# A change to a kernel

A Trainium2 kernel in raw Bass. Each change is traced through the code before it is run; then its result is given, and at the end why.

## The inputs

From the reference program:

~~~python
kernel_name = 'mk_xattn_ffn_d1_seqx_r4_7d5f06'
~~~

The reference program's inputs, by name, type and shape:

~~~text
x: float32 [32, 256, 256]
ctx_1024: float32 [32, 256, 256]
mask_BxS2_bf0: bool [32, 256]
L0_xattn_Wq: float32 [256, 1024]
L0_xattn_Wk: float32 [256, 1024]
L0_xattn_Wv: float32 [256, 1024]
L0_xattn_Wo: float32 [1024, 256]
L0_xattn_bo: float32 [256]
L0_ffn_router_w: float32 [32, 256]
L0_ffn_router_b: float32 [32]
L0_ffn_weights1: float32 [32, 256, 64]
L0_ffn_bias1: float32 [32, 64]
L0_ffn_weights2: float32 [32, 64, 256]
L0_ffn_bias2: float32 [32, 256]
~~~

## The kernel

This version passes the check below. Parts that the changes do not touch are left out, as marked.

~~~python
import numpy as np
import concourse.bass as bass
import concourse.mybir as mybir
from contextlib import ExitStack
F32 = mybir.dt.float32
F32R = mybir.dt.float32r
BF16 = mybir.dt.bfloat16
I32 = mybir.dt.int32
U32 = mybir.dt.uint32
U8 = mybir.dt.uint8
ALU = mybir.AluOpType
ACT = mybir.ActivationFunctionType
AX = mybir.AxisListType
NB = 32
NS = 256
NE = 32
NT = 95
ROW = 260
FMAX = float(np.finfo(np.float32).max)
MASKED = FMAX / 2
LP = 2
LO = 3
NX, NY = 12, 8
def ev_router(b):
    return 8 * (b + 2) - 1 if b < NB - 1 else NS + 2
def ev_rank(b):
    return 8 * (b + 2) + 1 if b < NB - 1 else NS + 3
def xattn_moe(nc, ctxT, x, mask, wq, wk, wv, wo, bo, rwT, rb, w1, b1T, w2a, kf, ki, out):
    es = ExitStack()
    sems = {}
    def sem(name):
        if name not in sems:
            sems[name] = es.enter_context(nc.semaphore(name))
        return sems[name]
    def sb(name, shape, d=F32):
        return es.enter_context(nc.sbuf_tensor(name, shape, d))
    XS = nc.dram_tensor("xs_tiles", (96 * 128, ROW), F32, kind="Internal").ap()
    UD = nc.dram_tensor("u_rows", (NB, 256), F32, kind="Internal").ap()
    with es:
# ... lines 40 to 44 left out
        STG = sb("STG", [128, 8192])
        W2 = STG
        B1 = sb("B1", [64, NE])
        RW = sb("RW", [128, 2, NE])
        RB = sb("RB", [128, 2 * NE])
        BO = sb("BO", [128, 256])
        KF = sb("KF", [128, 672])
        KI = sb("KI", [128, 64], I32)
        IDN, CMK, IOE = KF[:, 0:128], KF[:, 128:512], KF[:, 512:544]
        LT, ON = sb("LT", [128, 128], BF16), sb("ON", [128, 128], BF16)
        MHALF = sb("MHALF", [128, 2])
        CT = sb("CT", [128, 2, 256])
        X = [sb(f"X{k}", [128, 2, 256]) for k in range(2)]
        XN = sb("XN", [128, 2, 256])
        st1, mv1 = sb("st1", [128, 2, 6]), sb("mv1", [128, 2, 2])
        st2 = sb("st2", [128, 2, 6])
        xTh = [sb(f"xTh{k}", [128, 2, 256], F32R) for k in range(2)]
        xTl = [sb(f"xTl{k}", [128, 2, 256], F32R) for k in range(2)]
        cTh = [sb(f"cTh{k}", [128, 2, 256], F32R) for k in range(2)]
        cTl = [sb(f"cTl{k}", [128, 2, 256], F32R) for k in range(2)]
        VV = sb("VV", [128, 4096])
        V = [VV[:, 2048 * k:2048 * k + 2048].rearrange("p (n c) -> p n c", n=2) for k in range(2)]
        MU = [sb(f"MU{k}", [128, 256], U8) for k in range(2)]
        KB = sb("KB", [128, 256])
        MB = [sb(f"MB{k}", [128, 384]) for k in range(2)]
        UB = sb("UB", [128, 256])
        XB = [sb(f"XB{k}", [128, 2, 256]) for k in range(2)]
        DA = [sb(f"DA{k}", [128, 2]) for k in range(2)]
        XR = [sb(f"XR{k}", [128, 2, ROW]) for k in range(2)]
        X2 = sb("X2", [128, 2, 256])
        X2T = sb("X2T", [128, 2, 256])
        QKA = [sb(f"QKA{k}", [128, 512], F32R) for k in range(2)]
        QKB = [sb(f"QKB{k}", [128, 512], F32R) for k in range(2)]
        KLA = [sb(f"KLA{k}", [128, 256], F32R) for k in range(2)]
        KLB = [sb(f"KLB{k}", [128, 256], F32R) for k in range(2)]
        QK = (QKA, QKB)
        KL = (KLA, KLB)
        P = [sb(f"P{k}", [128, 2, 384]) for k in range(2)]
        PT = [sb(f"PT{k}", [128, 2, 384]) for k in range(2)]
        BI = [sb(f"BI{k}", [128, 4]) for k in range(2)]
        SU = [sb(f"SU{k}", [128, 4]) for k in range(2)]
        RC = [sb(f"RC{k}", [128, 4]) for k in range(2)]
        OTh = [sb(f"OTh{k}", [128, 256], F32R) for k in range(2)]
        OTl = [sb(f"OTl{k}", [128, 256], F32R) for k in range(2)]
        LG = sb("LG", [128, 2, NE])
        M8 = sb("M8", [128, 2, 8])
        I8 = sb("I8", [128, 2, 8], U32)
        IXF = sb("IXF", [128, 2])
        OH = sb("OH", [128, 2, NE])
        OHB = sb("OHB", [128, 2, NE], BF16)
        CU = [sb(f"CU{k}", [128, NE], BF16) for k in range(3)]
        RK = sb("RK", [128, 96])
        CAP, OFF1 = sb("CAP", [128, NE]), sb("OFF1", [128, NE])
        ra, rb_, rd, rg, ro, rf = (sb(f"r{k}", [128, NE]) for k in range(6))
        NTL = sb("NTL", [128, 1])
        ZE = sb("ZE", [128, NE])
        SEL = sb("SEL", [128, 2, NE])
        SLF = sb("SLF", [128, 2])
        SLI = [sb(f"SLI{k}", [128, 2], I32) for k in range(2)]
        MF = sb("MF", [1, NB], U8)
        MFm = sb("MFm", [1, 1])
        FLG = sb("FLG", [1, 1], I32)
        EI = sb("EI", [1, NT], I32)
        ps = [es.enter_context(nc.psum_tensor(f"ps{k}", [128, 512], F32)) for k in range(8)]
        SBK, TBK = ps[0:2], ps[2:4]
        PVB, QKK, OUTB, MI = ps[4], ps[5], ps[6], ps[7]
        def cut(w, size):
            flat = w if len(w.shape) == 2 else w[:, :, :].rearrange("p a b -> p (a b)")
            return [flat[:, size * k:size * (k + 1)] for k in range(flat.shape[1] // size)]
        TXR = cut(VV[:, 0:ROW * NX], ROW)
        TW1 = cut(VV[:, ROW * NX:ROW * NX + 768], 128)
        TX2, TXT, THT = cut(P[0], 256), cut(P[1], 256), cut(PT[0], 128)[0:3]
        TY = (cut(PT[1], 256) + cut(X[0], 256) + cut(X[1], 256) + cut(CT, 256))[0:NY]
        waited = {}
        def W(e, name, val):
            key = (id(e), name)
            if val > 0 and waited.get(key, 0) < val:
                waited[key] = val
                e.wait_ge(sem(name), val)
        def chain(e, first=None):
            last = [first]
            def link(name, counts, fn, alone=False):
                if last[0] is not None and not alone:
                    W(e, *last[0])
                fn().then_inc(sem(name), 1)
                counts[name] = counts.get(name, 0) + 1
                last[0] = (name, counts[name])
            return link
        def merge(main, fill):
            r, k = [], 0
            for i, m in enumerate(main):
                r.append(m)
                while k < len(fill) and k * len(main) < (i + 1) * len(fill):
                    r.append(fill[k])
                    k += 1
            return r + fill[k:]
        QI = ((0, 256), (256, 384))
        with nc.Block() as block:
            @block.sync
            def _(e):
                def load_x(b):
                    W(e, "g_xb", b - 1)
                    e.dma_start(X[b % 2][:, :, :], x[b].rearrange("(n p) c -> p n c", p=128)).then_inc(sem(f"l_x{b % 2}"), 16)
                def load_c(b):
                    W(e, "v_c", b)
                    e.dma_start(CT[:, :, :], ctxT[b].rearrange("(k p) t -> p k t", p=128)).then_inc(sem("l_c"), 16)
                def load_m(b):
                    W(e, "g_kb", b - 1)
                    e.dma_start(MU[b % 2][:, :], mask[b].partition_broadcast(128)).then_inc(sem(f"l_m{b % 2}"), 16)
                def load_u(b):
                    W(e, "g_xb", b)
                    e.dma_start(UB[:, :], UD[b].partition_broadcast(128)).then_inc(sem("l_ub"), 16)
# ... lines 157 to 172 left out
                W(e, "g_z", 1)
                e.dma_start(UD[:, :], X2[0:NB, 0, :]).then_inc(sem("l_u"), 16)
                W(e, "l_u", 16)
                W(e, "v_flag", 1)
                with e.If(e.value_load(FLG[0:1, 0:1]) > 0):
                    for b in range(NB):
                        if b > 1:
                            e.wait_ge(sem("u_red"), b - 1)
                        e.dma_start(PT[b % 2][:, :, 0:256], ctxT[b].rearrange("(k p) t -> p k t", p=128)).then_inc(sem(f"u_l{b % 2}"), 16)
                    e.wait_ge(sem("u_cp"), 2)
                    e.dma_start(UD[:, :], XB[1][0:NB, 1, :]).then_inc(sem("u_st"), 16)
# ... lines 184 to 190 left out
                for q in range(4):
                    e.dma_start(XS.rearrange("(n p) c -> p n c", p=128)[:, 24 * q:24 * q + 24, :],
                                XR[1][:, 0:1, :].to_broadcast([128, 24, ROW])).then_inc(sem("l_pre"), 16)
                def dup(t):
                    for h in range(2):
                        a, z = (slice(0, 64), slice(64, 128))[::1 - 2 * h]
                        W(e, "a_q", 2 * t + h + 1)
                        e.dma_start(QK[h][t % 2][z, 256:512].bitcast(F32), QK[h][t % 2][a, 256:512].bitcast(F32)).then_inc(sem(f"l_d{t % 2}"), 16)
# ... lines 199 to 223 left out
            def _(e):
                def mm(out_, l, r, start, stop=False):
                    return e.matmul(out_, l, r, start=start, stop=stop, skip_group_check=True)
                def mm3(out_, lh, ll, rh, rl, start, stop):
                    mm(out_, lh, rh, start)
                    mm(out_, lh, rl, False)
                    return mm(out_, ll, rh, False, stop)
                def score(t, h, it, part):
                    q, m = QK[h][t % 2], (QK[h][t % 2], KL[h][t % 2])[part]
                    a, z = QI[it]
                    c0 = 256 * (1 - part)
                    i = mm(SBK[h][:, a:z], q[:, 128 * (1 - it):128 * (2 - it)], m[:, c0:c0 + z - a], part == 0, part == 1)
                    if it == 1 and part == 1:
                        i.then_inc(sem("p_s"), 1)
                def tr(t, h, j):
                    a = (128, 256, 0)[j]
                    i = e.transpose(TBK[h][:, a:a + 128], P[t % 2][:, h, 128 * j:128 * j + 128], IDN)
                    if j == 2:
                        i.then_inc(sem("p_t"), 1)
                def scores(t):
                    s, v = t < NS, t >= 1
# ... lines 245 to 263 left out
                def qk(t):
                    b, p = t // 8, t % 8
                    W(e, "v_q", t)
                    W(e, "v_x", b + 1)
                    for k in range(2):
                        w = slice(128 * p, 128 * p + 128)
                        mm3(QKK[:, 0:256], Wqh[:, k, w], Wql[:, k, w], xTh[b % 2][:, k, :], xTl[b % 2][:, k, :], k == 0, k == 1)
                    W(e, "v_c", b + 1)
                    for k in range(2):
                        i = mm3(QKK[:, 256:512], Wkh[:, k, w], Wkl[:, k, w], cTh[b % 2][:, k, :], cTl[b % 2][:, k, :], k == 0, k == 1)
                    i.then_inc(sem("p_qk"), 1)
                def pv(u):
                    b, p = u // 8, u % 8
                    W(e, "a_v", 4 * (b + 1))
                    W(e, "a_t", u + 1)
                    W(e, "v_t", u + 1)
                    W(e, "v_o", u)
                    for j in range(2):
                        for h in range(2):
                            c = 128 * p + 64 * h
                            i = mm(PVB[64 * h:64 * h + 64, 128 * j:256], V[b % 2][:, j, c:c + 64],
                                   PT[u % 2][:, h, 256 * j:256 + 128 * j], j == 0, j == 1)
                    return i
                def router(b):
                    W(e, "a_x2", b + 1)
                    W(e, "l_r", 64)
                    for n in range(2):
                        for k in range(2):
                            i = mm(PVB[:, 256 + 32 * n:288 + 32 * n], X2T[:, k, 128 * n:128 * n + 128], RW[:, k, :], k == 0, k == 1)
                    return i
                def rank(b):
                    W(e, "v_oh", b + 1)
                    for n in range(3):
                        o = PVB[:, 320 + 32 * n:352 + 32 * n]
                        i = mm(o, ON[:, :], CU[(2 * b + n) % 3][:, :], True, n == 2)
                        if n < 2:
                            i = mm(o, LT[:, :], OHB[:, n, :], False, True)
                    return i
                def outp(u):
                    b, p = u // 8, u % 8
                    W(e, "v_o", u + 1)
                    if p == 0:
                        W(e, "v_x1", b)
                    for n in range(2):
                        i = mm3(OUTB[:, 256 * n:256 * n + 256], OTh[u % 2][:, 128 * n:128 * n + 128],
                                OTl[u % 2][:, 128 * n:128 * n + 128], Woh[:, p, :], Wol[:, p, :], p == 0 and n == 0, p == 7)
                    i.then_inc(sem("p_o"), 1)
                def four(dst, src):
                    for k in range(2):
                        for n in range(2):
                            i = e.transpose(dst[:, 256 * k + 128 * n:256 * k + 128 * n + 128], src[:, n, 128 * k:128 * k + 128], IDN)
                    return i
                def tx(b):
                    W(e, "v_xn", b + 1)
                    W(e, "a_x2", b - 2)
                    W(e, "a_v", 4 * b)
                    four(MI, XN).then_inc(sem("p_x"), 1)
                def vproj(b, g):
                    n, half = g // 2, g % 2
                    W(e, "v_c", b + 1)
                    W(e, "v_x", b + 1)
                    W(e, "a_v", 4 * b + g)
                    for k in range(2):
                        w = slice(512 * half, 512 * half + 512)
                        tok = slice(128 * n, 128 * n + 128)
                        i = mm3(MI[:, :], cTh[b % 2][:, k, tok], cTl[b % 2][:, k, tok], Wvh[:, k, w], Wvl[:, k, w], k == 0, k == 1)
                    i.then_inc(sem("p_v"), 1)
                def tx2(b):
                    W(e, "v_x2", b + 1)
                    W(e, "a_v", 4 * min(b + 3, NB))
                    four(MI, X2).then_inc(sem("p_x2"), 1)
                W(e, "l_k", 16)
                tx(0)
                W(e, "v_w", 2)
                qk(0)
# ... lines 339 to 376 left out
                        i.then_inc(sem("p_pv"), 1)
# ... lines 378 to 386 left out
                router(NB - 1).then_inc(sem("p_pv"), 1)
                rank(NB - 1).then_inc(sem("p_pv"), 1)
# ... lines 389 to 395 left out
                for k in range(NT + 2):
                    if k < NT:
# ... lines 398 to 401 left out
                        i.then_inc(sem("p_tx"), 1)
                    if 1 <= k <= NT:
                        m = k - 1
                        W(e, "a_tx", m + 1)
# ... lines 406 to 419 left out
            def _(e):
                def exps(t, h):
                    for it in range(2):
                        a, z = QI[it]
                        c = 2 * h + it
                        W(e, "v_m", 4 * t + 2 * h + 2)
                        W(e, "p_t", 2 * (t - 2) + h + 1)
                        e.activation(P[t % 2][:, h, a:z], SBK[h][:, a:z], ACT.Exp, bias=BI[t % 2][:, c:c + 1], scale=-1.0,
                                     accum_out=SU[t % 2][:, c:c + 1]).then_inc(sem("a_e"), 1)
                def ev_t(u):
                    W(e, "p_t", 2 * u + 1)
                    W(e, "p_pv", u - 1)
                    e.copy(PT[u % 2][:, 0, :], TBK[0][:, 0:384]).then_inc(sem("a_t"), 1)
                def ev_q(t):
                    W(e, "p_qk", t + 1)
                    e.copy(QKA[t % 2][0:64, :], QKK[0:64, :]).then_inc(sem("a_q"), 1)
                    e.copy(QKB[t % 2][64:128, :], QKK[64:128, :]).then_inc(sem("a_q"), 1)
                def ev_o(u):
                    W(e, "p_pv", u + 1)
                    W(e, "p_o", u - 1)
                    e.copy(OTh[u % 2][:, :], PVB[:, 0:256]).then_inc(sem("a_o"), 1)
                def ev_x(b):
                    W(e, "p_x", b + 1)
                    e.copy(xTh[b % 2][:, :, :].rearrange("p a b -> p (a b)"), MI[:, :]).then_inc(sem("a_x"), 1)
                def ev_c(b):
                    W(e, "l_c", 16 * (b + 1))
                    W(e, "p_qk", 8 * (b - 1))
                    W(e, "p_v", 4 * (b - 1))
                    e.copy(cTh[b % 2][:, :, :], CT[:, :, :]).then_inc(sem("a_c"), 1)
                def ev_v(b, g):
                    W(e, "p_v", 4 * b + g + 1)
                    W(e, "p_pv", 8 * (b - 1))
                    e.copy(V[b % 2][:, g // 2, 512 * (g % 2):512 * (g % 2) + 512], MI[:, :]).then_inc(sem("a_v"), 1)
                def ev_x2(b):
                    W(e, "p_x2", b + 1)
                    e.copy(X2T[:, :, :].rearrange("p a b -> p (a b)"), MI[:, :]).then_inc(sem("a_x2"), 1)
                def hi_w(k):
                    W(e, f"l_w{k}", 16)
                    e.copy((Wqh, Wkh, Wvh, Woh)[k][:, :, :].rearrange("p a b -> p (a b)"), STG[:, 2048 * k:2048 * k + 2048]).then_inc(sem("a_w"), 1)
                hi_w(0)
                hi_w(1)
# ... lines 461 to 467 left out
                    ev_v(0, g)
                for t in range(NS + 8):
                    b, p = t // 8, t % 8
                    if t < NS:
                        exps(t, 0)
                        exps(t, 1)
                    if 0 <= t - 1 < NS:
                        ev_t(t - 1)
                    if t + 2 < NS:
                        ev_q(t + 2)
                    if 0 <= t - LP < NS:
                        ev_o(t - LP)
                    if p == 1 and b + 1 < NB:
                        ev_x(b + 1)
                    if p == 2 and b + 1 < NB:
                        ev_c(b + 1)
                    if 3 <= p < 7 and b + 1 < NB:
# ... lines 485 to 488 left out
                W(e, "l_e", 48)
                for k in range(NT + 1):
                    if k < NT:
                        W(e, "p_tx", k + 1)
                        W(e, "p_h", k - 2)
                        e.copy(TXT[k % 3], ps[k % 2][:, 0:256]).then_inc(sem("a_tx"), 1)
                    if k >= 1:
                        m = k - 1
# ... lines 497 to 502 left out
            def _(e):
                n_ = {}
                def maxes(t, h):
                    for it in range(2):
                        a, z = QI[it]
                        c = 2 * h + it
                        def f(a=a, z=z, c=c):
                            W(e, "p_s", 2 * t + h + 1)
                            W(e, "g_mb", t // 8 + 1)
                            W(e, "a_e", 4 * (t - 2) + c + 1)
                            e.tensor_tensor_reduce(out=SBK[h][:, a:z], in0=SBK[h][:, a:z], in1=MB[t // 8 % 2][:, a:z],
                                                   scale=-0.125, scalar=FMAX, op0=ALU.add, op1=ALU.min,
                                                   accum_out=BI[t % 2][:, c:c + 1]).then_inc(sem("v_m"), 1)
                        yield f
                def alive(b):
                    t = 8 * b
                    W(e, "v_m", 4 * t + 2)
                    W(e, "v_x1", b - 1)
                    W(e, "g_xb", b - 1)
                    e.tensor_scalar(DA[b % 2][:, 0:1], BI[t % 2][:, 1:2], 1e36, None, op0=ALU.is_ge)
                    e.tensor_scalar(DA[b % 2][:, 1:2], BI[t % 2][:, 1:2], 1e36, None, op0=ALU.is_lt).then_inc(sem("v_da"), 1)
                def recip(t, h):
                    W(e, "a_e", 4 * t + 2 * h + 2)
                    e.reciprocal(RC[t % 2][:, 2 * h:2 * h + 2], SU[t % 2][:, 2 * h:2 * h + 2]).then_inc(sem("v_r"), 1)
                def ev_t(u):
                    W(e, "p_t", 2 * u + 2)
                    W(e, "p_pv", u - 1)
                    e.tensor_copy(PT[u % 2][:, 1, :], TBK[1][:, 0:384]).then_inc(sem("v_t"), 1)
                def lo_q(t):
                    k = t % 2
                    A, B = slice(0, 64), slice(64, 128)
                    def sub(dst, rows, c, h):
                        W(e, "a_q", 2 * t + h + 1)
                        return e.tensor_tensor(dst, QKK[rows, c:c + 256], QK[h][k][rows, c:c + 256].bitcast(F32), ALU.subtract)
                    yield lambda: sub(QKA[k][B, 0:256], A, 0, 0)
                    yield lambda: sub(KLA[k][A, :], A, 256, 0)
                    yield lambda: sub(QKB[k][A, 0:256], B, 0, 1)
                    yield lambda: sub(KLB[k][B, :], B, 256, 1).then_inc(sem("v_q"), 1)
                def lo_o(u):
                    W(e, "a_o", u + 1)
                    W(e, "p_o", u - 1)
                    e.tensor_tensor(OTl[u % 2][:, :], PVB[:, 0:256], OTh[u % 2][:, :].bitcast(F32), ALU.subtract).then_inc(sem("v_o"), 1)
                def lo_x(b):
                    W(e, "a_x", b + 1)
                    e.tensor_tensor(xTl[b % 2][:, :, :].rearrange("p a b -> p (a b)"), MI[:, :],
                                    xTh[b % 2][:, :, :].rearrange("p a b -> p (a b)").bitcast(F32), ALU.subtract).then_inc(sem("v_x"), 1)
                def lo_c(b):
                    W(e, "a_c", b + 1)
                    e.tensor_tensor(cTl[b % 2][:, :, :], CT[:, :, :], cTh[b % 2][:, :, :].bitcast(F32),
                                    ALU.subtract).then_inc(sem("v_c"), 1)
                def stats(c, src, st, mv):
                    return [lambda n=n: c("v_l", n_, lambda: e.bn_stats(st[:, n, :], src(n)), alone=n > 0) for n in range(2)] + \
                           [lambda n=n: c("v_l", n_, lambda: e.bn_aggr(mv(n), st[:, n, :]), alone=n > 0) for n in range(2)]
                def ln1a(b):
                    c = chain(e, ("v_xn", b))
                    return [lambda: W(e, f"l_x{b % 2}", 16 * (b // 2 + 1))] + stats(c, lambda n: X[b % 2][:, n, :], st1, lambda n: mv1[:, n, :]) + [
                        lambda: c("v_e1", n_, lambda: e.tensor_scalar(mv1[:, :, 1], mv1[:, :, 1], 1e-5, None, op0=ALU.add))]
                def ln1b(b):
                    def f(n):
                        W(e, "g_r1", b + 1)
                        W(e, "p_x", b)
                        i = e.tensor_scalar(XN[:, n, :], X[b % 2][:, n, :], mv1[:, n, 0:1], mv1[:, n, 1:2], op0=ALU.subtract, op1=ALU.mult)
                        if n == 1:
                            i.then_inc(sem("v_xn"), 1)
                    return [lambda: f(0), lambda: f(1)]
                def x1(b, n):
                    W(e, "p_o", 8 * b + 8)
                    W(e, "g_xb", b + 1)
                    W(e, "g_sc", 32 * (b - 1))
                    if b == 1:
                        W(e, "l_pre", 64)
                    if n == 0:
                        W(e, "v_da", b + 1)
                    i = e.scalar_tensor_tensor(out=XR[b % 2][:, n, 0:256], in0=OUTB[:, 256 * n:256 * n + 256],
                                               scalar=DA[b % 2][:, 1:2] if n == 0 else 1.0, in1=XB[b % 2][:, n, :],
                                               op0=ALU.mult, op1=ALU.add)
                    if n == 1:
                        i.then_inc(sem("v_x1"), 1)
                def ln2a(b):
                    c = chain(e, ("v_x1", b + 1))
                    r = XR[b % 2]
                    return stats(c, lambda n: r[:, n, 0:256], st2, lambda n: r[:, n, 256:258]) + [
                        lambda: c("v_e2", n_, lambda: e.tensor_scalar(r[:, :, 257], r[:, :, 257], 1e-5, None, op0=ALU.add))]
                def ln2b(b):
                    def f(n):
                        r = XR[b % 2]
                        W(e, "g_r2", b + 1)
                        W(e, "p_x2", b)
                        W(e, "l_u", 16)
                        i = e.tensor_scalar(X2[:, n, :], r[:, n, 0:256], r[:, n, 256:257], r[:, n, 257:258], op0=ALU.subtract, op1=ALU.mult)
                        if n == 1:
                            i.then_inc(sem("v_x2"), 1)
                    return [lambda: f(0), lambda: f(1)]
                def route1(b):
                    c = chain(e, ("p_pv", ev_router(b)))
                    ri = XR[b % 2].bitcast(I32)
                    ops = [("v_lg", lambda: e.tensor_tensor(LG[:, :, :].rearrange("p a b -> p (a b)"), PVB[:, 256:320], RB[:, :], ALU.add))]
                    for n in range(2):
                        ops.append(("v_c1", lambda n=n: e.max(M8[:, n, :], LG[:, n, :])))
                    for n in range(2):
                        ops.append(("v_c1", lambda n=n: e.max_index(I8[:, n, :], M8[:, n, :], LG[:, n, :])))
                    ops.append(("v_c1", lambda: e.tensor_copy(IXF[:, :], I8[:, :, 0])))
                    ops.append(("v_c1", lambda: e.tensor_copy(ri[:, :, 259], I8[:, :, 0])))
                    ops.append(("v_c1", lambda: e.tensor_copy(ri[:, :, 258], KI[:, 2 * b:2 * b + 2])))
                    for n in range(2):
                        ops.append(("v_c1", lambda n=n: e.tensor_scalar(OH[:, n, :], IOE, IXF[:, n:n + 1], None, op0=ALU.is_equal)))
                    ops.append(("v_c1", lambda: e.tensor_copy(OHB[:, :, :], OH[:, :, :])))
                    for n in range(2):
                        ops.append((("v_c1", "v_oh")[n], lambda n=n: e.tensor_tensor(
                            CU[(2 * b + n + 1) % 3][:, :], CU[(2 * b + n) % 3][:, :], OHB[:, n, :], ALU.add)))
                    return [lambda o=o: c(o[0], n_, o[1]) for o in ops]
                def route2(b):
                    c = chain(e, ("p_pv", ev_rank(b)))
                    cb, ob, fb = (w[:, :].unsqueeze(1).to_broadcast([128, 2, NE]) for w in (CAP, OFF1, rf))
                    tot, R = RK[:, 64:96], RK[:, 0:64].rearrange("p (n c) -> p n c", n=2)
                    ops = [
                        ("v_rk", lambda: e.tensor_copy(RK[:, :], PVB[:, 320:416])),
                        ("v_c2", lambda: e.tensor_tensor(ra[:, :], CAP[:, :], tot, ALU.is_lt)),
                        ("v_c2", lambda: e.scalar_tensor_tensor(out=rb_[:, :], in0=CAP[:, :], scalar=128.0, in1=tot, op0=ALU.add, op1=ALU.is_lt)),
                        ("v_c2", lambda: e.tensor_tensor(rd[:, :], ra[:, :], rb_[:, :], ALU.add)),
                        ("v_c2", lambda: e.tensor_tensor_scan(rg[:, :], rd[:, :], ZE[:, :], NTL[:, 0:1], op0=ALU.add, op1=ALU.add)),
                        ("v_c2", lambda: e.tensor_copy(NTL[:, :], rg[:, NE - 1:NE])),
                        ("v_c2", lambda: e.tensor_tensor(ro[:, :], rg[:, :], rd[:, :], ALU.subtract)),
                        ("v_c2", lambda: e.scalar_tensor_tensor(out=ro[:, :], in0=ro[:, :], scalar=128.0, in1=CAP[:, :], op0=ALU.mult, op1=ALU.subtract)),
                        ("v_c2", lambda: e.tensor_tensor(rf[:, :], ro[:, :], OFF1[:, :], ALU.subtract)),
                        ("v_c2", lambda: e.tensor_tensor(SEL[:, :, :], R, cb, ALU.is_ge)),
                        ("v_c2", lambda: e.tensor_tensor(SEL[:, :, :], SEL[:, :, :], fb, ALU.mult)),
                        ("v_c2", lambda: e.tensor_tensor(SEL[:, :, :], SEL[:, :, :], ob, ALU.add)),
                        ("v_c2", lambda: e.tensor_tensor(SEL[:, :, :], SEL[:, :, :], R, ALU.add)),
                        ("v_c2", lambda: e.tensor_tensor(SEL[:, :, :], SEL[:, :, :], OH[:, :, :], ALU.mult)),
                        ("v_c2", lambda: e.reduce_sum(SLF[:, :], SEL[:, :, :], AX.X)),
                        ("v_sl", lambda: e.tensor_copy(SLI[b % 2][:, :], SLF[:, :])),
                        ("v_c2", lambda: e.tensor_tensor(rf[:, :], rf[:, :], ra[:, :], ALU.mult)),
                        ("v_c2", lambda: e.tensor_tensor(OFF1[:, :], OFF1[:, :], rf[:, :], ALU.add)),
                        ("v_c2", lambda: e.scalar_tensor_tensor(out=CAP[:, :], in0=rd[:, :], scalar=128.0, in1=CAP[:, :], op0=ALU.mult, op1=ALU.add)),
                    ]
                    return [lambda: W(e, "v_c2", n_.get("v_c2", 0))] + [lambda o=o: c(o[0], n_, o[1]) for o in ops]
                W(e, "l_mf", 16)
                c = chain(e)
                c("v_c0", n_, lambda: e.reduce_max(MFm[:, :], MF[:, :], AX.X))
                c("v_flag", n_, lambda: e.tensor_copy(FLG[:, :], MFm[:, :]))
                for f in ln1a(0) + ln1b(0) + ln1a(1):
                    f()
                def lo_w(k):
                    h, l = ((Wqh, Wql), (Wkh, Wkl), (Wvh, Wvl), (Woh, Wol))[k]
                    W(e, "a_w", k + 1)
                    e.tensor_tensor(l[:, :, :].rearrange("p a b -> p (a b)"), STG[:, 2048 * k:2048 * k + 2048],
                                    h[:, :, :].rearrange("p a b -> p (a b)").bitcast(F32), ALU.subtract).then_inc(sem("v_w"), 1)
                lo_w(0)
                lo_w(1)
                lo_c(0)
                lo_x(0)
                lo_w(2)
                lo_w(3)
                for f in [*lo_q(0), *lo_q(1)] + ln1b(1):
                    f()
                W(e, "l_k", 16)
                e.tensor_copy(LT[:, :], KF[:, 544:672])
                for w in (CAP, OFF1, NTL, ZE, CU[0]):
                    i = e.memset(w[:, :], 0.0)
                i.then_inc(sem("v_c0"), 1)
# ... lines 664 to 667 left out
                with e.If(e.value_load(FLG[0:1, 0:1]) > 0):
                    for b in range(NB):
                        e.wait_ge(sem(f"u_l{b % 2}"), 16 * (b // 2 + 1))
                        e.reduce_sum(XB[0][:, :, b], PT[b % 2][:, :, 0:256], AX.X).then_inc(sem("u_red"), 1)
                    e.wait_ge(sem("u_red"), NB)
                    e.tensor_scalar(XB[0][:, :, 0:NB], XB[0][:, :, 0:NB], 1.0 / 256, None, op0=ALU.mult).then_inc(sem("u_mean"), 1)
                    e.wait_ge(sem("u_pe"), 1)
                    e.tensor_copy(XB[1][:, 0, :], ps[0][:, 0:256]).then_inc(sem("u_cp"), 1)
                    e.wait_ge(sem("u_pe"), 2)
                    e.tensor_copy(XB[1][0:NB, 1, :], ps[1][0:NB, 0:256]).then_inc(sem("u_cp"), 1)
                for t in range(NS + 8):
                    b, p = t // 8, t % 8
                    main, fill = [], []
                    if t < NS:
                        main += [*maxes(t, 0), *maxes(t, 1)]
                        if p == 0:
                            main += [lambda: alive(b)]
                        main += [lambda: recip(t, 0)]
                    if 0 <= t - 1 < NS:
                        main += [lambda: ev_t(t - 1)]
                    if t < NS:
                        main += [lambda: recip(t, 1)]
                    if t + 2 < NS:
                        main += list(lo_q(t + 2))
                    if 0 <= t - LP < NS:
                        main += [lambda: lo_o(t - LP)]
                    if p == 1 and b >= 2:
                        r1 = route1(b - 2)
                        main, fill = r1[:1] + main, fill + r1[1:]
                    if p == 1 and b + 1 < NB:
                        main += [lambda: lo_x(b + 1)]
                    if p == 2 and b + 1 < NB:
                        main += [lambda: lo_c(b + 1)]
                    if p == 3 and 1 <= b <= NB:
                        fill += [lambda: x1(b - 1, 0), lambda: x1(b - 1, 1)] + ln2a(b - 1)
                    if p == 3 and b >= 2:
                        r2 = route2(b - 2)
                        main = r2[:2] + main
                    if p == 4 and b >= 2:
                        fill += r2[2:11]
                    if p == 5 and b >= 2:
                        fill += r2[11:]
                    if p == 5 and 1 <= b <= NB:
                        fill += ln2b(b - 1)
                    if p == 6 and b + 2 < NB:
                        fill += ln1a(b + 2)
                    if p == 7 and b + 2 < NB:
                        fill += ln1b(b + 2)
                    for f in merge(main, fill):
                        f()
                for f in route1(NB - 1) + route2(NB - 1):
                    f()
                W(e, "l_ei", 16)
                W(e, "l_e", 48)
                W(e, "p_pv", NS)
                for k in range(NT + 2):
                    if k < NT:
                        W(e, f"l_t{k % NX}", 16 * (k // NX + 1))
                        W(e, "p_tx", k - 2)
                        r = TXR[k % NX]
                        e.tensor_scalar(TX2[k % 3], r[:, 0:256], r[:, 256:257], r[:, 257:258],
                                        op0=ALU.subtract, op1=ALU.mult).then_inc(sem("v_tx"), 1)
                        W(e, "p_h", k - 5)
                        ex = e.value_load(EI[0:1, k:k + 1], min_val=0, max_val=NE - 1)
                        e.tensor_copy(TW1[k % 6], W1[:, bass.ds(ex, 1), :].rearrange("p a b -> p (a b)")).then_inc(sem("v_tw"), 1)
                    if k >= 2:
                        m = k - 2
                        W(e, "p_y", m + 1)
                        W(e, f"g_o{m % NY}", 16 * (m // NY))
                        e.scalar_tensor_tensor(out=TY[m % NY], in0=ps[4 + m % 2][:, 0:256], scalar=0.0, in1=TXR[m % NX][:, 0:256],
                                               op0=ALU.max, op1=ALU.add).then_inc(sem("v_y"), 1)
            @block.gpsimd
            def _(e):
                def norm(t, h):
                    W(e, "v_r", 2 * t + h + 1)
                    for it in range(2):
                        a, z = QI[it]
                        c = 2 * h + it
                        i = e.tensor_scalar(P[t % 2][:, h, a:z], P[t % 2][:, h, a:z], RC[t % 2][:, c:c + 1], 1.0,
                                            op0=ALU.mult, op1=ALU.mult)
                    i.then_inc(sem("g_n"), 1)
                def key_bias(b):
                    W(e, f"l_m{b % 2}", 16 * (b // 2 + 1))
                    W(e, "g_mb", b)
                    e.tensor_scalar(KB[:, :], MU[b % 2][:, :], -MASKED, 1.0, op0=ALU.mult, op1=ALU.mult).then_inc(sem("g_kb"), 1)
                def mask_bias(b):
                    W(e, "g_kb", b + 1)
                    W(e, "v_m", 32 * (b - 1))
                    W(e, "l_k", 16)
                    e.tensor_tensor(MB[b % 2][:, 0:256], CMK[:, 0:256], KB[:, :], ALU.add)
                    e.tensor_tensor(MB[b % 2][:, 256:384], CMK[:, 256:384], KB[:, 0:128], ALU.add).then_inc(sem("g_ma"), 1)
                def mask_clamp(b):
                    W(e, "g_ma", b + 1)
                    e.tensor_scalar(MB[b % 2][:, :], MB[b % 2][:, :], -MASKED, 0.0, op0=ALU.max, op1=ALU.min).then_inc(sem("g_mb"), 1)
                def rows0(b):
                    W(e, f"l_x{b % 2}", 16 * (b // 2 + 1))
                    W(e, "l_ub", 16 * (b + 1))
                    W(e, "l_bo", 16)
                    W(e, "v_x1", b - 1)
                    e.tensor_tensor(XB[b % 2][:, 0, :], X[b % 2][:, 0, :], BO[:, :], ALU.add).then_inc(sem("g_xa"), 1)
                def rows1(b):
                    W(e, "v_da", b + 1)
                    e.tensor_scalar(UB[:, :], UB[:, :], DA[b % 2][:, 0:1], 1.0, op0=ALU.mult, op1=ALU.mult).then_inc(sem("g_ud"), 1)
                def rows2(b):
                    e.tensor_tensor(XB[b % 2][:, 1, :], X[b % 2][:, 1, :], BO[:, :], ALU.add)
                    W(e, "g_xa", b + 1)
                    W(e, "g_ud", b + 1)
                    e.tensor_tensor(XB[b % 2][:, 0, :], XB[b % 2][:, 0, :], UB[:, :], ALU.add).then_inc(sem("g_xb"), 1)
                def rstd1(b):
                    W(e, "v_e1", b + 1)
                    e.tensor_tensor(mv1[:, :, 1], mv1[:, :, 1], MHALF[:, :], ALU.pow).then_inc(sem("g_r1"), 1)
                def rstd2(b):
                    W(e, "v_e2", b + 1)
                    e.tensor_tensor(XR[b % 2][:, :, 257], XR[b % 2][:, :, 257], MHALF[:, :], ALU.pow).then_inc(sem("g_r2"), 1)
                def pack(b):
                    W(e, "v_sl", b + 1)
                    W(e, "g_r2", b + 1)
                    W(e, "l_pre", 64)
                    for n in range(2):
                        e.indirect_dma_start(XS, bass.IndirectOffsetOnAxis(ap=SLI[b % 2][:, n:n + 1], axis=0),
                                             XR[b % 2][:, n, :], None, bounds_check=NT * 128 - 1,
                                             oob_is_err=False).then_inc(sem("g_sc"), 16)
                sets = [(MHALF[:, :], -0.5), (X2[0:NB, 0, :], 0.0), (XR[1][:, 0, :], 0.0), (XR[1][:, 0, 258:259].bitcast(I32), 16384)]
                sets += [(KLA[k][64:128, :].bitcast(F32), 0.0) for k in range(2)]
                sets += [(KLB[k][0:64, :].bitcast(F32), 0.0) for k in range(2)]
                for n, (w, val) in enumerate(sets):
                    e.memset(w, val).then_inc(sem("g_i"), 1)
                    W(e, "g_i", n + 1)
                e.memset(ON[:, :], 1.0).then_inc(sem("g_z"), 1)
                W(e, "g_z", 1)
                rstd1(0)
                key_bias(0)
                mask_bias(0)
                mask_clamp(0)
                rstd1(1)
                for t in range(NS + 8):
                    b, p = t // 8, t % 8
                    if t < NS:
                        norm(t, 0)
                        norm(t, 1)
                    if p == 1 and b < NB:
# ... lines 809 to 813 left out
                    if p == 4 and b + 1 < NB:
                        key_bias(b + 1)
                    if p == 5 and b + 1 < NB:
                        mask_bias(b + 1)
                    if p == 6 and b + 1 < NB:
                        mask_clamp(b + 1)
                    if p == 4 and 1 <= b <= NB:
                        rstd2(b - 1)
                    if p == 6 and b >= 2:
                        pack(b - 2)
                    if p == 6 and b + 2 < NB:
                        rstd1(b + 2)
                W(e, "p_pv", NS)
                W(e, "g_r2", NB)
                e.memset(PT[0][64:65, 0, :], 1.0).then_inc(sem("g_one"), 1)
                W(e, "g_one", 1)
                pack(NB - 1)
                for k in range(NT):
                    W(e, "v_y", k + 1)
                    e.indirect_dma_start(out, bass.IndirectOffsetOnAxis(ap=TXR[k % NX][:, 258:259].bitcast(I32), axis=0),
                                         TY[k % NY], None, bounds_check=NB * 256 - 1, oob_is_err=False).then_inc(sem(f"g_o{k % NY}"), 16)
def kernel(x, ctx_1024, mask_BxS2_bf0, L0_xattn_Wq, L0_xattn_Wk, L0_xattn_Wv, L0_xattn_Wo, L0_xattn_bo, L0_ffn_router_w,
# ... lines 836 to 839 left out
    def kt(w, k):
        w = np.asarray(w)
        return w.reshape(k, 128, -1).transpose(1, 0, 2).reshape(128, -1)
    i, j = np.arange(128)[:, None], np.arange(256)[None, :]
    kf = np.concatenate([
        np.eye(128), np.where(j > i + 128, -MASKED, 0), np.where(j[:, :128] > i, -MASKED, 0),
        np.broadcast_to(np.arange(32), (128, 32)), j[:, :128] > i], 1).astype(np.float32)
    ki = (np.arange(64)[None, :] * 128 + np.arange(128)[:, None]).astype(np.int32)
# ... lines 848 to 857 left out
    for name, a in ins:
        a = np.ascontiguousarray(a)
        arrays[f"in_{name}"] = a
        args.append(nc.dram_tensor(f"in_{name}", a.shape, _mybir.dt.from_np(a.dtype), kind="ExternalInput").ap())
    args.append(nc.dram_tensor("out", (8192, 256), _mybir.dt.float32, kind="ExternalOutput").ap())
# ... lines 863 to 866 left out
~~~

## The check

Each version is built for the chip and then run in the instruction-level simulator with its race detector on. The run must end, and the outputs must be finite and agree with the reference within bounds. A version can fail by a data race, a semaphore race, a deadlock, NaN or inf, wrong values, a read of memory that it has not written, or a refusal by the build. The simulator fills memory that was never written with NaN and refuses most reads of bytes that still belong to an earlier tile.

## Change 1, to the kernel above

~~~diff
--- before.py
+++ after.py
@@ -21,6 +21,7 @@
 LP = 2
 LO = 3
 NX, NY = 12, 8
+LY = 4
 def ev_router(b):
     return 8 * (b + 2) - 1 if b < NB - 1 else NS + 2
 def ev_rank(b):
@@ -58,6 +59,7 @@
         XN = sb("XN", [128, 2, 256])
         st1, mv1 = sb("st1", [128, 2, 6]), sb("mv1", [128, 2, 2])
         st2 = sb("st2", [128, 2, 6])
+        nm = [sb(f"nm{k}", [128, 2]) for k in range(2)]
         xTh = [sb(f"xTh{k}", [128, 2, 256], F32R) for k in range(2)]
         xTl = [sb(f"xTl{k}", [128, 2, 256], F32R) for k in range(2)]
         cTh = [sb(f"cTh{k}", [128, 2, 256], F32R) for k in range(2)]
@@ -314,7 +316,7 @@
                             i = e.transpose(dst[:, 256 * k + 128 * n:256 * k + 128 * n + 128], src[:, n, 128 * k:128 * k + 128], IDN)
                     return i
                 def tx(b):
-                    W(e, "v_xn", b + 1)
+                    W(e, "g_xn", b + 1)
                     W(e, "a_x2", b - 2)
                     W(e, "a_v", 4 * b)
                     four(MI, XN).then_inc(sem("p_x"), 1)
@@ -329,7 +331,7 @@
                         i = mm3(MI[:, :], cTh[b % 2][:, k, tok], cTl[b % 2][:, k, tok], Wvh[:, k, w], Wvl[:, k, w], k == 0, k == 1)
                     i.then_inc(sem("p_v"), 1)
                 def tx2(b):
-                    W(e, "v_x2", b + 1)
+                    W(e, "g_x2", b + 1)
                     W(e, "a_v", 4 * min(b + 3, NB))
                     four(MI, X2).then_inc(sem("p_x2"), 1)
                 W(e, "l_k", 16)
@@ -426,10 +428,10 @@
                         W(e, "p_t", 2 * (t - 2) + h + 1)
                         e.activation(P[t % 2][:, h, a:z], SBK[h][:, a:z], ACT.Exp, bias=BI[t % 2][:, c:c + 1], scale=-1.0,
                                      accum_out=SU[t % 2][:, c:c + 1]).then_inc(sem("a_e"), 1)
-                def ev_t(u):
-                    W(e, "p_t", 2 * u + 1)
+                def ev_t(u, h):
+                    W(e, "p_t", 2 * u + h + 1)
                     W(e, "p_pv", u - 1)
-                    e.copy(PT[u % 2][:, 0, :], TBK[0][:, 0:384]).then_inc(sem("a_t"), 1)
+                    e.copy(PT[u % 2][:, h, :], TBK[h][:, 0:384]).then_inc(sem(("a_t", "v_t")[h]), 1)
                 def ev_q(t):
                     W(e, "p_qk", t + 1)
                     e.copy(QKA[t % 2][0:64, :], QKK[0:64, :]).then_inc(sem("a_q"), 1)
@@ -471,10 +473,11 @@
                     if t < NS:
                         exps(t, 0)
                         exps(t, 1)
-                    if 0 <= t - 1 < NS:
-                        ev_t(t - 1)
                     if t + 2 < NS:
                         ev_q(t + 2)
+                    if 0 <= t - 1 < NS:
+                        ev_t(t - 1, 0)
+                        ev_t(t - 1, 1)
                     if 0 <= t - LP < NS:
                         ev_o(t - LP)
                     if p == 1 and b + 1 < NB:
@@ -554,17 +557,9 @@
                     return [lambda n=n: c("v_l", n_, lambda: e.bn_stats(st[:, n, :], src(n)), alone=n > 0) for n in range(2)] + \
                            [lambda n=n: c("v_l", n_, lambda: e.bn_aggr(mv(n), st[:, n, :]), alone=n > 0) for n in range(2)]
                 def ln1a(b):
-                    c = chain(e, ("v_xn", b))
+                    c = chain(e, ("g_xn", b))
                     return [lambda: W(e, f"l_x{b % 2}", 16 * (b // 2 + 1))] + stats(c, lambda n: X[b % 2][:, n, :], st1, lambda n: mv1[:, n, :]) + [
                         lambda: c("v_e1", n_, lambda: e.tensor_scalar(mv1[:, :, 1], mv1[:, :, 1], 1e-5, None, op0=ALU.add))]
-                def ln1b(b):
-                    def f(n):
-                        W(e, "g_r1", b + 1)
-                        W(e, "p_x", b)
-                        i = e.tensor_scalar(XN[:, n, :], X[b % 2][:, n, :], mv1[:, n, 0:1], mv1[:, n, 1:2], op0=ALU.subtract, op1=ALU.mult)
-                        if n == 1:
-                            i.then_inc(sem("v_xn"), 1)
-                    return [lambda: f(0), lambda: f(1)]
                 def x1(b, n):
                     W(e, "p_o", 8 * b + 8)
                     W(e, "g_xb", b + 1)
@@ -583,16 +578,6 @@
                     r = XR[b % 2]
                     return stats(c, lambda n: r[:, n, 0:256], st2, lambda n: r[:, n, 256:258]) + [
                         lambda: c("v_e2", n_, lambda: e.tensor_scalar(r[:, :, 257], r[:, :, 257], 1e-5, None, op0=ALU.add))]
-                def ln2b(b):
-                    def f(n):
-                        r = XR[b % 2]
-                        W(e, "g_r2", b + 1)
-                        W(e, "p_x2", b)
-                        W(e, "l_u", 16)
-                        i = e.tensor_scalar(X2[:, n, :], r[:, n, 0:256], r[:, n, 256:257], r[:, n, 257:258], op0=ALU.subtract, op1=ALU.mult)
-                        if n == 1:
-                            i.then_inc(sem("v_x2"), 1)
-                    return [lambda: f(0), lambda: f(1)]
                 def route1(b):
                     c = chain(e, ("p_pv", ev_router(b)))
                     ri = XR[b % 2].bitcast(I32)
@@ -641,7 +626,7 @@
                 c = chain(e)
                 c("v_c0", n_, lambda: e.reduce_max(MFm[:, :], MF[:, :], AX.X))
                 c("v_flag", n_, lambda: e.tensor_copy(FLG[:, :], MFm[:, :]))
-                for f in ln1a(0) + ln1b(0) + ln1a(1):
+                for f in ln1a(0) + ln1a(1):
                     f()
                 def lo_w(k):
                     h, l = ((Wqh, Wql), (Wkh, Wkl), (Wvh, Wvl), (Woh, Wol))[k]
@@ -654,7 +639,7 @@
                 lo_x(0)
                 lo_w(2)
                 lo_w(3)
-                for f in [*lo_q(0), *lo_q(1)] + ln1b(1):
+                for f in [*lo_q(0), *lo_q(1)]:
                     f()
                 W(e, "l_k", 16)
                 e.tensor_copy(LT[:, :], KF[:, 544:672])
@@ -683,8 +668,6 @@
                         if p == 0:
                             main += [lambda: alive(b)]
                         main += [lambda: recip(t, 0)]
-                    if 0 <= t - 1 < NS:
-                        main += [lambda: ev_t(t - 1)]
                     if t < NS:
                         main += [lambda: recip(t, 1)]
                     if t + 2 < NS:
@@ -707,12 +690,8 @@
                         fill += r2[2:11]
                     if p == 5 and b >= 2:
                         fill += r2[11:]
-                    if p == 5 and 1 <= b <= NB:
-                        fill += ln2b(b - 1)
                     if p == 6 and b + 2 < NB:
                         fill += ln1a(b + 2)
-                    if p == 7 and b + 2 < NB:
-                        fill += ln1b(b + 2)
                     for f in merge(main, fill):
                         f()
                 for f in route1(NB - 1) + route2(NB - 1):
@@ -720,7 +699,7 @@
                 W(e, "l_ei", 16)
                 W(e, "l_e", 48)
                 W(e, "p_pv", NS)
-                for k in range(NT + 2):
+                for k in range(NT + LY):
                     if k < NT:
                         W(e, f"l_t{k % NX}", 16 * (k // NX + 1))
                         W(e, "p_tx", k - 2)
@@ -730,8 +709,8 @@
                         W(e, "p_h", k - 5)
                         ex = e.value_load(EI[0:1, k:k + 1], min_val=0, max_val=NE - 1)
                         e.tensor_copy(TW1[k % 6], W1[:, bass.ds(ex, 1), :].rearrange("p a b -> p (a b)")).then_inc(sem("v_tw"), 1)
-                    if k >= 2:
-                        m = k - 2
+                    if k >= LY:
+                        m = k - LY
                         W(e, "p_y", m + 1)
                         W(e, f"g_o{m % NY}", 16 * (m // NY))
                         e.scalar_tensor_tensor(out=TY[m % NY], in0=ps[4 + m % 2][:, 0:256], scalar=0.0, in1=TXR[m % NX][:, 0:256],
@@ -758,7 +737,7 @@
                     e.tensor_tensor(MB[b % 2][:, 256:384], CMK[:, 256:384], KB[:, 0:128], ALU.add).then_inc(sem("g_ma"), 1)
                 def mask_clamp(b):
                     W(e, "g_ma", b + 1)
-                    e.tensor_scalar(MB[b % 2][:, :], MB[b % 2][:, :], -MASKED, 0.0, op0=ALU.max, op1=ALU.min).then_inc(sem("g_mb"), 1)
+                    e.tensor_scalar(MB[b % 2][:, :], MB[b % 2][:, :], 0.0, -MASKED, op0=ALU.min, op1=ALU.max).then_inc(sem("g_mb"), 1)
                 def rows0(b):
                     W(e, f"l_x{b % 2}", 16 * (b // 2 + 1))
                     W(e, "l_ub", 16 * (b + 1))
@@ -773,12 +752,25 @@
                     W(e, "g_xa", b + 1)
                     W(e, "g_ud", b + 1)
                     e.tensor_tensor(XB[b % 2][:, 0, :], XB[b % 2][:, 0, :], UB[:, :], ALU.add).then_inc(sem("g_xb"), 1)
-                def rstd1(b):
-                    W(e, "v_e1", b + 1)
-                    e.tensor_tensor(mv1[:, :, 1], mv1[:, :, 1], MHALF[:, :], ALU.pow).then_inc(sem("g_r1"), 1)
-                def rstd2(b):
-                    W(e, "v_e2", b + 1)
-                    e.tensor_tensor(XR[b % 2][:, :, 257], XR[b % 2][:, :, 257], MHALF[:, :], ALU.pow).then_inc(sem("g_r2"), 1)
+                def norm_rows(b, var, mean, neg, src, dst, e_in, e_r, e_n, e_out, waits):
+                    W(e, e_in, b + 1)
+                    e.tensor_tensor(var, var, MHALF[:, :], ALU.pow).then_inc(sem(e_r), 1)
+                    W(e, e_out, b)
+                    e.tensor_scalar(neg[:, :], mean, -1.0, 1.0, op0=ALU.mult, op1=ALU.mult).then_inc(sem(e_n), 1)
+                    W(e, e_r, b + 1)
+                    W(e, e_n, b + 1)
+                    for s_, v_ in waits:
+                        W(e, s_, v_)
+                    for n in range(2):
+                        i = e.tensor_scalar(dst[:, n, :], src(n), neg[:, n:n + 1], var[:, n:n + 1], op0=ALU.add, op1=ALU.mult)
+                    i.then_inc(sem(e_out), 1)
+                def ln1(b):
+                    norm_rows(b, mv1[:, :, 1], mv1[:, :, 0], nm[0], lambda n: X[b % 2][:, n, :], XN,
+                              "v_e1", "g_r1", "g_n1", "g_xn", [("p_x", b)])
+                def ln2(b):
+                    r = XR[b % 2]
+                    norm_rows(b, r[:, :, 257], r[:, :, 256], nm[1], lambda n: r[:, n, 0:256], X2,
+                              "v_e2", "g_r2", "g_n2", "g_x2", [("p_x2", b), ("l_u", 16)])
                 def pack(b):
                     W(e, "v_sl", b + 1)
                     W(e, "g_r2", b + 1)
@@ -795,11 +787,11 @@
                     W(e, "g_i", n + 1)
                 e.memset(ON[:, :], 1.0).then_inc(sem("g_z"), 1)
                 W(e, "g_z", 1)
-                rstd1(0)
+                ln1(0)
                 key_bias(0)
                 mask_bias(0)
                 mask_clamp(0)
-                rstd1(1)
+                ln1(1)
                 for t in range(NS + 8):
                     b, p = t // 8, t % 8
                     if t < NS:
@@ -817,14 +809,14 @@
                         mask_bias(b + 1)
                     if p == 6 and b + 1 < NB:
                         mask_clamp(b + 1)
-                    if p == 4 and 1 <= b <= NB:
-                        rstd2(b - 1)
+                    if p == 5 and 1 <= b <= NB:
+                        ln2(b - 1)
                     if p == 6 and b >= 2:
                         pack(b - 2)
-                    if p == 6 and b + 2 < NB:
-                        rstd1(b + 2)
+                    if p == 7 and b + 2 < NB:
+                        ln1(b + 2)
                 W(e, "p_pv", NS)
-                W(e, "g_r2", NB)
+                W(e, "g_x2", NB)
                 e.memset(PT[0][64:65, 0, :], 1.0).then_inc(sem("g_one"), 1)
                 W(e, "g_one", 1)
                 pack(NB - 1)
~~~

### Trace

1. The diff in order.
   - `LY = 4` is added.
   - `nm`, two [128,2] F32 buffers, is added.
   - PE `tx` and `tx2` wait on `g_xn` and `g_x2` instead of `v_xn` and `v_x2`.
   - ACT `ev_t(u, h)` copies both TBK banks into PT and increments `a_t` or `v_t`; it moves behind `ev_q(t + 2)`.
   - Vector loses `ev_t`, `ln1b` and `ln2b`, with their waits `p_t`, `p_pv`, `g_r1`, `p_x`, `g_r2`, `p_x2`, `l_u`; `ln1a` now chains from `g_xn`.
   - The vector tail retires tile `k - LY`.
   - `mask_clamp` swaps its min and max.
   - GpSimd replaces `rstd1`/`rstd2` with `norm_rows` as `ln1`/`ln2`, moved to p 7 and p 5; the end wait becomes `g_x2`.

2. `nm` adds 16 bytes per partition, a small growth. Semaphores: `g_n1`, `g_n2`, `g_xn`, `g_x2` come, `v_xn` and `v_x2` go; a net two.

3. Operand legality. ACT reads PSUM bank ps3 (`TBK[1]`) and writes SBUF, as it does for ps2. `norm_rows` touches only `mv1`, `XR`, `X`, `XN`, `X2`, `nm` and `MHALF`, all SBUF, so the GpSimd ban on PSUM is not met. Its two pointer scalars `neg[:, n:n+1]` and `var[:, n:n+1]` are both F32 [128,1]; slicing `mv1[:, :, 1]` or `r[:, :, 257]` leaves a partition scalar at stride. (x + (-mean))·rstd equals the removed (x - mean)·rstd.

4. Inside `norm_rows`, could GpSimd read its own stale results? The Trainium skill's GPSIMD page says consecutive Pool instructions are no barrier between cores. Here pow increments `e_r`, the negation increments `e_n`, and both are waited to b+1 before the row loop. Before `neg` is rewritten, `W(e, e_out, b)` waits for the previous rows. `neg` is written before first read. `e_out` hangs on n=1 only; each core does its share of n=0 first, and completion needs all eight cores, so n=0 is covered.

5. The vector side of `ln1`. `v_e1` comes after a wait on the full `v_l` count, so both `bn_aggr` results, means included, are in place. `ln1a(b)` rewrites `st1` and `mv1` after `g_xn >= b`, hence after GpSimd finished with b-1. Start: `ln1a(0)` → `v_e1`=1 → `ln1(0)` → `g_xn`=1 → `tx(0)` → `p_x`=1, and `ln1a(1)` → `v_e1`=2. `ln1(1)` needs `v_e1`=2, `g_xn`=1, `p_x`=1, all reachable; GpSimd then enters its loop.

6. Steady state, b=10: at p=6 vector runs `ln1a(12)`, needing `g_xn` 12, from `ln1(11)` at block 9 p=7. At p=7 GpSimd runs `ln1(12)`, needing `v_e1` 13 and `p_x` 12, that is `tx(11)`; ACT's `ev_x(11)` at p=1 of the block already consumed it. The last is `ln1(31)` at block 29. No loop of waits appears.

7. Can `X` be reloaded under the moved read? `load_x(b)` waits `g_xb` b-1, that is `rows2(b-2)`. That follows `g_ud`, then `v_da`, then the scores of 8(b-2), `v_x`, `a_x`, `p_x`, `tx(b-2)` and finally `g_xn`. The read of `X` in `ln1(b-2)` is ordered before it by semaphores.

8. `ln2`: x1(b) overwrites `XR[b % 2]`, now read by GpSimd `ln2(b-2)`. `pack` waits only `g_r2` of that pair, so is the row read covered? `pack(b-2)` also waits `v_sl` b-1, which comes from `route2`, `rank`, `router` (`a_x2`), `tx2` and `g_x2` b-1. x1 waits `g_sc` 32(b-1), behind that pack. Column 256 is untouched, so the scattered rows still carry mean and rstd. `X2` keeps its waits on `p_x2` and `l_u`. `ln2(31)` runs at b=32, p=5, inside the 264 trips, so `g_x2` reaches NB.

9. `ev_t` on ACT. `v_t` has one incrementer, still one per u, now after the bank-3 copy. The write to `PT[u % 2][:, 1, :]` keeps `p_pv` u-1. In the `If` branch vector reads PT; ACT's first PT write follows `p_t`, which follows exps(0), `v_m` and vector's later maxes, so the removed same-queue order is replaced.

10. Other orders vector's `ev_t` may have supplied: recip(t) rewrites `RC[t % 2]` read by norm(t-2). It waits `a_e` of t; exps(t) waits `p_t` of t-2, whose transposes need the normalised P. The lines tying that transpose to `g_n` are in `scores`, partly left out. The path through `a_e` does not involve the removed `ev_t`. SU and BI hold through `p_t` and `a_e`. The `PVB` reads of route1 and route2 were never behind the same trip's `ev_t`.

11. Does `ev_q(t + 2)` ahead of `ev_t(t - 1)` lock? `ev_q` needs `qk(t+2)`, which needs `v_q` t+2 from vector trip t-1. PE's pv(t-2) in trip t needs `a_t` t-1, from ACT trip t-1 after `ev_q(t+1)`, which needs `qk(t+1)` from PE trip t-1. At t=10: pv(8) ← ev_t(8) in ACT trip 9 ← qk(11) in PE trip 9. The PE loop body is left out; the prologue's two `lo_q` and LP=2 agree with this placement. Vector's lo_q(t+2) waits only for `a_q`, no longer behind `p_t`.

12. The tail with LY=4. Vector trip k waits `p_tx` k-2 and `p_h` k-5, then `p_y` k-3. y(k-4) belongs to PE trip k-2; reusing one of the two banks needs `v_y` of k-6, retired in vector trip k-2. The waits in that PE loop are left out. At k=20: y(16) needs y(14) retired, done at k=18. `TXR` slot m%12 is read at k=m+4 and reloaded only for m+12. TY waits `g_o` as before. The last trip is k=98, m=94, so all 95 tiles retire.

13. `mask_clamp`: MB values are 0, -MASKED or about -2·MASKED; min with 0 then max with -MASKED gives the same result. `merge` with an empty main returns fill whole.

14. Weighing: no certain fault is found. The riskiest new access is GpSimd's read of `XR` and `X` rows against vector and DMA reuse, closed by `W(e, "v_sl", b + 1)` in `pack` and by the `g_xn` wait in `tx`. What remains is the unseen PE loop against the swapped ACT order. The forecast is a pass.

Verdict before the run: it passes the check (chance of passing: 83 in 100).

### Result

The version passed the check.

## Why change 1 passed

A near version failed with a data race:

~~~text
RaceCondition: Serialization hazard (Pool instruction with Q7 core 4 writing SBUF partitions 64-79 then Pool instruction with Q7 core 0 writing SBUF partitions 64-79): the earlier instruction is Pool instruction #1610 and engine Pool is only synchronized with Pool instructions through #1608 when the current instruction issues; two Q7 cores both reading, or both writing, the same 16 SBUF partitions at the same time can corrupt data and hang the Pool engine (seen on trn2 hardware). Make the Pool engine wait for the earlier instruction's completion before it issues the current one.
Earlier instruction:
[cut]
~~~

From that version to this one:

~~~diff
--- before.py
+++ after.py
@@ -22,4 +22,5 @@
 LO = 3
 NX, NY = 12, 8
+LY = 4
 def ev_router(b):
     return 8 * (b + 2) - 1 if b < NB - 1 else NS + 2
@@ -699,5 +700,5 @@
                 W(e, "l_e", 48)
                 W(e, "p_pv", NS)
-                for k in range(NT + 2):
+                for k in range(NT + LY):
                     if k < NT:
                         W(e, f"l_t{k % NX}", 16 * (k // NX + 1))
@@ -709,6 +710,6 @@
                         ex = e.value_load(EI[0:1, k:k + 1], min_val=0, max_val=NE - 1)
                         e.tensor_copy(TW1[k % 6], W1[:, bass.ds(ex, 1), :].rearrange("p a b -> p (a b)")).then_inc(sem("v_tw"), 1)
-                    if k >= 2:
-                        m = k - 2
+                    if k >= LY:
+                        m = k - LY
                         W(e, "p_y", m + 1)
                         W(e, f"g_o{m % NY}", 16 * (m // NY))
@@ -816,5 +817,5 @@
                         ln1(b + 2)
                 W(e, "p_pv", NS)
-                W(e, "g_r2", NB)
+                W(e, "g_x2", NB)
                 e.memset(PT[0][64:65, 0, :], 1.0).then_inc(sem("g_one"), 1)
                 W(e, "g_one", 1)
~~~

The place that could most easily have broken is GpSimd's tail. `e.memset(PT[0][64:65, 0, :], 1.0)` starts at partition 64, and by the rule Q7 cores count from the operand's start partition, so core 0 writes there. In the full-height `norm_rows` instructions, core 4 writes partitions 64-79. The rule is the message's: two cores both reading, or both writing, the same 16 partitions need a completion wait between them. The Trainium skill's GPSIMD page adds that consecutive Pool instructions are no barrier.

In the kernel before, the last such Pool instruction was `rstd2`, whose own increment is `g_r2`, so `W(e, "g_r2", NB)` sufficed. Now `ln2(31)` issues pow, negation and two row instructions, and only the last carries `g_x2`. The near version kept `g_r2`; `norm_rows` had already waited `W(e, e_r, b + 1)` to 32, so the helper `W` emits nothing more. The message fits: synchronized through #1608 (likely the negation, by `e_n`), racing with #1610 (likely the second row write of `X2`), and a later instruction whose core 0 writes 64-79 (likely the memset).

`W(e, "g_x2", NB)` asks for 32, while `norm_rows` had reached 31, so a real wait is emitted.

The trace in hindsight. Step 4 applied the right rule inside `norm_rows`, and step 8 showed that `g_x2` reaches NB, so the wait ends. The deciding place was passed over: step 1 lists the end wait, but no step asks why the memset at partition 64 needs it, and step 14 ranks the `XR` and `X` reads as riskiest. Steps 10, 11 and 12 rest partly on left-out PE lines, as they say for `scores` and the loops. The pass settles in the simulator the doubts about the swapped ACT order and the `LY` tail; nothing is settled about the chip.

To carry over. When a Pool stage gains instructions after its old semaphore, check that a later Pool instruction with a different start partition waits on the new last increment, and that a cached wait helper still emits that wait.
